# A change to a kernel

A Trainium2 kernel in raw Bass for eight cores. Each change is traced through the code before it is run; then its result is given, and at the end why.

## The inputs

The reference program's inputs, by name, type and shape, before any split over the cores:

~~~text
L0_attn_x: float32 [16, 512, 128]
L0_attn_ig_w: float32 [8, 16, 16]
L0_attn_ig_b: float32 [8, 16]
L0_attn_ag_w: float32 [8, 16, 16]
L0_attn_ag_b: float32 [8, 16]
L0_attn_a_param: float32 [128]
L0_ffn_wqkv: float32 [2, 128, 1536]
L0_ffn_q_scale: float32 [2, 64]
L0_ffn_k_scale: float32 [2, 64]
L0_ffn_wo: float32 [2, 512, 128]
L0_ffn_ln_g: float32 [2, 128]
L0_ffn_ln_b: float32 [2, 128]
L0_ffn_w1: float32 [2, 128, 682]
L0_ffn_b1: float32 [2, 682]
L0_ffn_w2: float32 [2, 341, 128]
L0_ffn_b2: float32 [2, 128]
~~~

## The kernel

This version passes the check below. Parts that the changes do not touch are left out, as marked.

~~~python
from contextlib import ExitStack
from itertools import count
import numpy as np
import concourse.bass as bass
from concourse import mybir
F32 = mybir.dt.float32
BF16 = mybir.dt.bfloat16
F32R = mybir.dt.float32r
ALU = mybir.AluOpType
ACT = mybir.ActivationFunctionType
AX = mybir.AxisListType
P = 128
CORES = 8
ALL_SEQS, TOKENS, DIM = 16, 512, 128
SEQS = ALL_SEQS // CORES
TPS = TOKENS // P
HEADS, DH, WINDOW = 8, 64, 64
INNER = HEADS * DH
# ... lines 19 to 22 left out
NCH = len(CHUNKS)
HALF = DIM // 2
WIDE = SEQS * P
# ... lines 26 to 31 left out
UNIT, PAIR, BETWEEN, NORMS, ONCE = range(5)
PE_AT = {
    UNIT: dict(qk=(-0.274, -0.244), values=(-0.012, 0.656), turn_q=(0.857, 0.963), turn_k=(0.987, 0.97),
               scores=(1.513, 1.032), probs_0=(2.031, 1.77), probs_1=(2.297, 1.851), times_v0=(2.388, 2.002),
# ... lines 36 to 40 left out
ACT_AT = {
# ... lines 42 to 44 left out
    BETWEEN: dict(copy_x=4.813, gate_tanh=5.581, decays=6.055, multiplier=6.58, prefixes=6.733),
    NORMS: dict(copy_y0=8.8),
# ... lines 47 to 65 stand in the diff
    PAIR: dict(store=17.01),
    BETWEEN: dict(),
    NORMS: dict(),
# ... lines 69 to 74 stand in the diff
MASKED = 1e25
HIGHEST = 3.0e38
C_IDENT, C_MASK, C_ROPE = 0, P, 3 * P
# ... lines 78 to 91 left out
    first = np.concatenate([np.concatenate([own, np.full_like(prev, MASKED)], 1), odd_rows], 0)
    other = np.concatenate([np.concatenate([own, prev], 1), odd_rows], 0)
    c[:, C_MASK:C_MASK + P], c[:, C_MASK + P:C_MASK + 2 * P] = first, other
    half = np.arange(0, DH, 2, dtype=np.float32)
    inv = (np.float32(1.0) / np.float32(10000.0) ** (half / np.float32(DH))).astype(np.float32)
# ... lines 97 to 99 left out
    scale = base[None, :] ** ((pos - TOKENS // 2) / float(WINDOW // 2))[:, None]
# ... lines 101 to 110 left out
        self.n, self.par = n, n % 2
        self.m, self.seq = divmod(n, SEQS)
# ... lines 113 to 116 left out
        self.m, self.n, self.par = m, SEQS * m, m % 2
# ... lines 118 to 120 left out
        self.cols = slice(P * self.tile, P * (self.tile + 1))
        self.cols_up = slice(P * self.tile + 1, P * (self.tile + 1) + 1)
        self.last = self.layer == LAYERS - 1
        self.begun = (self.call + 1) * TPS + self.tile
        self.ended = self.call * TPS + self.tile
        self.next = m + 1 if self.tile < TPS - 1 else m
# ... lines 127 to 138 left out
        for stage, after in when[UNIT].items():
            steps.append((start(u.n) + (after[u.par] if isinstance(after, tuple) else after), u.n, stage, u))
    return [(stage, u) for _, _, stage, u in sorted(steps, key=lambda step: step[:3])]
def due(value):
    return max(value, 0)
def build(nc, x_in, wqkv_in, wo_in, w1_in, w2_in, gate_in, small_in, consts, out):
    with ExitStack() as ctx:
        def sb(name, shape, dt=F32):
            return ctx.enter_context(nc.sbuf_tensor(name, shape, dt))
        def sem(name):
            return ctx.enter_context(nc.semaphore(name))
# ... lines 150 to 163 left out
        ones_bf = sb("ones_bf", [P, P], BF16)
        scratch = sb("scratch", [P, 8])
# ... lines 166 to 168 left out
        xs = sb("xs", [P, SEQS, TPS, DIM])
        Y = sb("Y", [P, SEQS, TOKENS + 1])
        Ym = sb("Ym", [P, SEQS, TOKENS + 1])
        hT = sb("hT", [P, 2, SEQS, P], F32R)
        hT_lo = sb("hT_lo", [P, 2, SEQS, P], F32R)
        sq = sb("sq", [P, 2 * INNER])
        rot = sb("rot", [P, 2, 2 * INNER])
        rsin = sb("rsin", [P, 2, 2 * INNER])
# ... lines 177 to 184 stand in the diff
        KT = sb("KT", [P, 4, SEQS, TPS, P])
        Vb = sb("Vb", [P, SEQS, TPS, HEADS, DH + 1])
        Va = sb("Va", [P, SEQS, TPS, HEADS, DH + 1])
        S = sb("S", [P, 2, 2, 4, P])
        mn = sb("mn", [P, 2, 8])
        PT = sb("PT", [P, 2, 2, 4, P])
        rinv = sb("rinv", [P, 2, 8])
        O = sb("O", [P, 2, HEADS, DH])
        OT = sb("OT", [P, 2, 4, SEQS, P])
        st6 = sb("st6", [P, SEQS, 6])
# ... lines 195 to 198 left out
        nb = sb("nb", [P, SEQS, DIM])
        mT = sb("mT", [P, 2, WIDE])
        gl = sb("gl", [P, 2, NCH, WIDE])
        gT = sb("gT", [P, 2, NCH, WIDE])
        yst = sb("yst", [P, 2 * TPS, SEQS, 6])
        ymv = sb("ymv", [P, 2 * TPS, SEQS, 2])
        yrs = sb("yrs", [P, 2 * TPS, SEQS])
        yn = sb("yn", [P, SEQS, DIM])
        xst = sb("xst", [P, TPS, SEQS, 6])
        xmv = sb("xmv", [P, TPS, SEQS, 2])
        xrs = sb("xrs", [P, TPS, SEQS])
        xn = sb("xn", [P, SEQS, DIM])
        R_n = sb("R_n", [P, WIDE])
        R_gate = sb("R_gate", [P, 2, WIDE])
        R_m = sb("R_m", [P, WIDE])
# ... lines 214 to 219 left out
        R_h = sb("R_h", [P, SEQS, P])
        ident = cst[:, C_IDENT:C_IDENT + P]
        twins = [ctx.enter_context(nc.psum_tensor(f"banks{2 * n}{2 * n + 1}", [P, 2, 512], F32)) for n in range(4)]
        banks = [twins[n // 2][:, n % 2] for n in range(8)]
# ... lines 224 to 228 left out
        set_p, set_d, set_b1, set_z, set_y = sem("set_p"), sem("set_d"), sem("set_b1"), sem("set_z"), sem("set_y")
        set_hi, set_lo, set_lo_v, set_lo_next = sem("set_hi"), sem("set_lo"), sem("set_lo_v"), sem("set_lo_next")
        set_rope, set_rope_2, set_rope_next, set_gb = (
            sem("set_rope"), sem("set_rope_2"), sem("set_rope_next"), sem("set_gb"))
        set_w1, set_dec = sem("set_w1"), sem("set_dec")
        pe_qk, pe_v, pe_qT, pe_kT = sem("pe_qk"), sem("pe_v"), sem("pe_qT"), sem("pe_kT")
# ... lines 235 to 241 stand in the diff
        dv_xst, dv_xag = sem("dv_xst"), sem("dv_xag")
        dv_gx, dv_G, dv_L = sem("dv_gx"), sem("dv_G"), sem("dv_L")
        dv_w, dv_S, dv_h, dv_x2 = sem("dv_w"), sem("dv_S"), sem("dv_h"), sem("dv_x2")
        dv_yst, dv_yag = sem("dv_yst"), sem("dv_yag")
        ac_hi, ac_sq, ac_ln, ac_rt, ac_rn, ac_v = (
            sem("ac_hi"), sem("ac_sq"), sem("ac_ln"), sem("ac_rt"), sem("ac_rn"), sem("ac_v"))
        ac_qT, ac_kT, ac_P, ac_OT = sem("ac_qT"), sem("ac_kT"), sem("ac_P"), sem("ac_OT")
        ac_nb, ac_mT, ac_gl = sem("ac_nb"), sem("ac_mT"), sem("ac_gl")
        ac_xT, ac_gate, ac_a, ac_m = sem("ac_xT"), sem("ac_gate"), sem("ac_a"), sem("ac_m")
# ... lines 251 to 270 stand in the diff
            return pair_cols.rearrange("p (s n) -> p s n", s=SEQS)
        block = ctx.enter_context(nc.Block())
# ... lines 273 to 277 left out
        def _(sp):
            def load_tile(t):
                sp.dma_start(xs[:, :, t, :], x_t[:, :, t, :]).then_inc(load_x[t], 16)
            def load_part(n):
                cols = slice(INNER * n, INNER * (n + 1))
# ... lines 283 to 318 left out
            stages = dict(move_values=move_values, store=store)
# ... lines 320 to 325 left out
        def _(pe):
# ... lines 327 to 329 left out
            def times_wqkv(o, u, n):
                cols = slice(INNER * n, INNER * (n + 1))
                hi, lo = hT[:, u.m % 2, u.seq], hT_lo[:, u.m % 2, u.seq]
                pe.matmul(o, hi, wqkv_hi[:, u.layer, cols], start=True, stop=False)
                pe.matmul(o, lo, wqkv_hi[:, u.layer, cols], start=False, stop=False)
# ... lines 335 to 347 stand in the diff
                times_wqkv(banks[bank], u, 2).then_inc(pe_v, 1)
                read[bank] = (ac_v, u.n + 1)
            def turn(bank, chunks, done, reader):
                pe.wait_ge(*free(bank))
                for c, chunk in enumerate(chunks):
                    m = pe.transpose(banks[bank][:, P * c:P * (c + 1)], chunk, ident)
                m.then_inc(done, 1)
# ... lines 355 to 389 stand in the diff
                    pe.wait_ge(moved[u.seq][u.tile], moves_done(u.tile, passes))
                    if u.tile > 0:
                        pe.wait_ge(moved[u.seq][u.tile - 1], moves_done(u.tile - 1, passes))
# ... lines 393 to 398 left out
                m.then_inc(pe_O, 1)
                read[bank] = (dv_O, u.n + 1)
# ... lines 401 to 409 stand in the diff
                for c in range(4):
                    m = pe.matmul(banks[bank][:, 0:WIDE], wo[:, p.layer, c, :], OT[:, p.par, c],
                                  start=(c == 0), stop=(c == 3))
                m.then_inc(pe_wo, 1)
# ... lines 414 to 428 stand in the diff
                                      w1[:, p.layer, HID * n + first:HID * n + first + rows], mT[:, p.par, :],
                                      start=True, stop=True)
                    m.then_inc(pe_h, 1)
                    read[bank] = (dv_gg, NCH * p.m + c + 1)
# ... lines 433 to 439 stand in the diff
                        rows = rows_down(c)
                        pe.wait_ge(dv_gg, NCH * p.m + c + 1)
                        m = pe.matmul(banks[bank][:, 0:WIDE], w2[0:rows, p.layer, c, :], gT[0:rows, p.par, c, :],
                                      start=(c == 0), stop=(c == NCH - 1))
                else:
                    for s in range(SEQS):
                        o = banks[bank][:, P * s:P * (s + 1)]
                        for c in range(NCH):
                            rows = rows_down(c)
# ... lines 449 to 452 left out
                        pe.matmul(o[:, 0:HALF], Ym[:, s, p.cols], cst[:, 0:HALF], start=False, stop=False)
                        m = pe.matmul(o[:, HALF:P], Ym[HALF:P, s, p.cols_up], cst[HALF:P, HALF:P], start=False, stop=True)
# ... lines 455 to 461 stand in the diff
                for l in range(LAYERS):
                    for n in range(2):
                        for c, (first, rows) in enumerate(CHUNKS):
                            col = (l * 2 + n) * NCH + c
                            m = pe.matmul(banks[bank][0:rows, 2 * col:2 * col + 1],
                                          w1[:, l, HID * n + first:HID * n + first + rows],
                                          small[:, S_LNB + l:S_LNB + l + 1], start=True, stop=True)
# ... lines 469 to 478 stand in the diff
                    m = pe.matmul(banks[bank][:, WIDE * n:WIDE * (n + 1)], gate_w[:, n, :], R_n[:], start=True, stop=True)
                m.then_inc(pe_gate, 1)
# ... lines 481 to 491 stand in the diff
                          out_proj=out_proj, norm_T=norm_T, bias_of_w1=bias_of_w1, x_T=x_T, gates=gates, back=back,
                          y0_T=y0_T)
# ... lines 494 to 496 left out
        def _(act):
            def copy(out_, in_):
                return act.activation(out_, in_, ACT.Copy)
# ... lines 500 to 504 left out
            def hi(p):
                if p.layer == 0:
                    act.wait_ge(ac_y0, p.call * TPS + p.tile + 1)
                else:
                    act.wait_ge(dv_y, p.m - TPS + 1)
                act.wait_ge(pe_v, due(SEQS * (p.m - 1)))
# ... lines 511 to 579 stand in the diff
                act.wait_ge(dv_gx, p.ended)
# ... lines 581 to 587 stand in the diff
                act.wait_ge(ac_gate, p.ended + 1)
                act.wait_ge(set_dec, 1)
                act.wait_ge(po_nx, p.ended)
# ... lines 591 to 597 stand in the diff
                act.wait_ge(dv_L, p.ended + 1)
                act.wait_ge(dv_w, p.ended)
                tables(LOG_EXP)
                act.activation(R_rec[:], R_L[:].rearrange("p s n -> p (s n)"), ACT.Exp, scale=-1.0)
                act.wait_ge(dv_h, p.ended)
                act.activation(R_pc[:], R_L[:], ACT.Exp).then_inc(ac_pc, 1)
            def copy_y0(p):
                act.wait_ge(pe_y0, p.begun + 1)
                act.wait_ge(set_y, 1)
                if p.call >= 0:
# ... lines 608 to 614 stand in the diff
                act.wait_ge(load_w[n], 16)
                copy(wqkv_hi[:, 0, cols], w_in[:, cols]).then_inc(set_hi, 1)
            def round_next(p):
                act.wait_ge(load_wn, 16)
                copy(wqkv_hi[:, 1], w_in[:]).then_inc(set_hi, 1)
# ... lines 620 to 629 left out
            stages = dict(hi=hi, squares=squares, values=values, norms=norms, copy_q=copy_q, copy_k=copy_k,
# ... lines 631 to 638 left out
        def _(pool):
# ... lines 640 to 651 left out
            def lo(p):
                pool.wait_ge(ac_hi, p.m + 1)
                pool.tensor_tensor(hT_lo[:, p.par], Y[:, :, p.cols], hT[:, p.par], ALU.subtract).then_inc(po_lo, 1)
            def rotate(u, n):
                pool.wait_ge(dv_rope, 2 * u.n + 1 + n)
                heads = slice(HEADS * n, HEADS * (n + 1))
# ... lines 658 to 665 stand in the diff
                                   ALU.mult).then_inc(po_k, 1)
            def less(u, half):
                pool.wait_ge(dv_mn, 2 * u.n + 1 + half)
                s4 = S[:, u.par, half]
                least = mn[:, u.par, 4 * half:4 * half + 4].unsqueeze(2).broadcast_to([P, 4, P])
                pool.tensor_tensor(s4, s4, least, ALU.subtract).then_inc(po_S, 1)
            def inverse_std(p):
                pool.wait_ge(dv_ag, p.m + 1)
                pool.tensor_scalar(mv[:, :, 1], mv[:, :, 1], EPS, None, ALU.add).then_inc(po_ve, 1)
                pool.wait_ge(ac_nb, p.m)
                pool.tensor_scalar(nm[:], mv[:, :, 0], -1.0, None, ALU.mult)
                pool.wait_ge(po_ve, p.m + 1)
# ... lines 678 to 705 stand in the diff
                pool.tensor_tensor(R_gx[:], R_gx[:], R_m[:], ALU.mult).then_inc(po_nx, 1)
            def rope_1(p):
                pool.wait_ge(load_c, LOADS_C)
                pool.wait_ge(load_r, LOADS_R)
                v, scale = rope_and_scale(1, slice(0, TPS))
                pool.tensor_tensor(v, v, scale, ALU.mult).then_inc(set_rope_next, 1)
            def rope_rest(p):
                pool.wait_ge(load_c, LOADS_C)
                pool.wait_ge(load_r, LOADS_R)
                v, scale = rope_and_scale(0, slice(1, TPS))
                pool.tensor_tensor(v, v, scale, ALU.mult).then_inc(set_rope_2, 1)
            def rest_part(n):
                cols = slice(INNER * n, INNER * (n + 1))
# ... lines 719 to 727 stand in the diff
        @block.vector
        def _(dve):
# ... lines 730 to 734 left out
            dve.memset(Y[:, :, 0:1], 0.0).then_inc(set_y, 1)
            def rope_of(u, n):
                dve.wait_ge((pe_qT, pe_kT)[n], due(u.n - 1))
# ... lines 738 to 768 stand in the diff
                mask = cst[:, C_MASK + (0 if u.tile == 0 else P):][:, 0:P]
# ... lines 770 to 799 stand in the diff
                dve.wait_ge(pe_mid, p.m + 1)
# ... lines 801 to 807 stand in the diff
                dve.wait_ge(po_nb, p.m)
                settle(dve)
# ... lines 810 to 812 left out
            def gated(p):
                for c, (_, rows) in enumerate(CHUNKS):
# ... lines 815 to 826 stand in the diff
                                                 op1=ALU.add)
                else:
                    dve.wait_ge(po_lo, p.next + 1)
# ... lines 830 to 832 left out
            def rest_wv(p):
                cols = slice(2 * INNER, 3 * INNER)
# ... lines 835 to 837 left out
            def rope_0(p):
                dve.wait_ge(load_c, LOADS_C)
                dve.wait_ge(load_r0, 16)
                v, scale = rope_and_scale(0, slice(0, 1))
                dve.tensor_tensor(v, v, scale, ALU.mult).then_inc(set_rope, 1)
            def rest_next(p):
                dve.wait_ge(set_hi, 4)
                dve.tensor_tensor(wqkv_lo[:, 1], w_in[:], wqkv_hi[:, 1], ALU.subtract).then_inc(set_lo_next, 1)
# ... lines 846 to 852 stand in the diff
                for l in range(LAYERS):
                    m = dve.tensor_scalar(w1[:, l], w1[:, l], small[:, S_LNG + l:S_LNG + l + 1], None, ALU.mult)
# ... lines 855 to 885 left out
            def x_stats(p):
                dve.wait_ge(dv_y, p.m + 1)
                stats(xst[:, p.ended], p, dv_xst)
            def x_aggr(p):
                dve.wait_ge(dv_xst, p.ended + 1)
                aggregate(xmv[:, p.ended], xst[:, p.ended], dv_xag)
            def scan(to, of, add, first, done):
                for s in range(SEQS):
# ... lines 894 to 899 stand in the diff
                scan(R_G[:, :, p.cols_up], R_gate[:, 1, :], one_col, lambda s: R_G[:, s, before:before + 1], dv_G)
            def floor(p):
                dve.wait_ge(dv_G, p.ended + 1)
                dve.wait_ge(set_dec, 1)
                dve.wait_ge(ac_pc, p.ended)
                dve.tensor_scalar(R_L[:], R_G[:, :, p.cols], decay[:, 0:1], float(np.log(1e-7)), ALU.mult, ALU.max)\
                    .then_inc(dv_L, 1)
            def gated_x(p):
# ... lines 908 to 911 left out
            def weigh_2(p):
# ... lines 913 to 915 left out
            def sums(p):
                dve.wait_ge(dv_w, p.ended + 1)
                dve.wait_ge(dv_h, due(p.ended - 1))
                scan(R_S[:, p.par], R_gx, zero_col, lambda s: R_S[:, 1 - p.par, s, P - 1:P] if p.tile else 0.0, dv_S)
            def state(p):
                dve.wait_ge(dv_S, p.ended + 1)
                dve.wait_ge(pe_back, p.ended)
                dve.tensor_tensor(R_h[:], R_pc[:], R_S[:, p.par], ALU.mult).then_inc(dv_h, 1)
# ... lines 924 to 930 stand in the diff
                stats(yst[:, p.begun], p, dv_yst)
            def y_aggr(p):
                dve.wait_ge(dv_yst, p.begun + 1)
# ... lines 934 to 943 stand in the diff
def kernel(L0_attn_x, L0_attn_ig_w, L0_attn_ig_b, L0_attn_ag_w, L0_attn_ag_b, L0_attn_a_param, L0_ffn_wqkv,
# ... lines 945 to 969 left out
    qk = np.stack([np.asarray(L0_ffn_q_scale, f), np.asarray(L0_ffn_k_scale, f)], axis=1)
# ... lines 971 to 984 left out
~~~

## The check

Each version is built for the chip and then run in the instruction-level simulator with its race detector on. The run must end, and the outputs must be finite and agree with the reference within bounds. A version can fail by a data race, a semaphore race, a deadlock, NaN or inf, wrong values, a read of memory that it has not written, or a refusal by the build. The simulator fills memory that was never written with NaN and refuses most reads of bytes that still belong to an earlier tile.

## Change 1, to the kernel above

~~~diff
--- before.py
+++ after.py
@@ -47,19 +47,19 @@
     ONCE: dict(round_wq=-133.572, round_wk=-41.347, round_wv=-16.994, round_next=1.21, half_bias=-28.971,
                exp_of_a=-47.999)}
 POOL_AT = {
-    UNIT: dict(rotate_q=(-0.504, -0.382), rotate_k=(0.039, -0.215), norm_k=(0.388, -0.113), less_0=(0.924, 0.783),
+    UNIT: dict(rotate_q=(-0.504, -0.382), rotate_k=(0.039, -0.215), refine=(0.3, -0.13), norm_k=(0.388, -0.113), less_0=(0.924, 0.783),
                less_1=(1.121, 0.936)),
     PAIR: dict(lo=-2.117, inverse_std=3.402),
-    BETWEEN: dict(x_norm=4.779, one_less=6.721, weigh=7.054),
-    NORMS: dict(y_norm=8.398),
+    BETWEEN: dict(x_std=4.779, weigh=7.054),
+    NORMS: dict(y_std=8.398),
     ONCE: dict(rest_wq=-22.0, rest_wk=-1.777, rope_rest=0.878, rope_1=2.692)}
 DVE_AT = {
-    UNIT: dict(rope_q=(-0.206, -0.237), rope_k=(0.295, 0.242), square_sums=(-0.18, -0.231), refine=(0.335, 0.422),
+    UNIT: dict(rope_q=(-0.206, -0.237), rope_k=(0.295, 0.242), square_sums=(-0.18, -0.231),
                row_least_0=(1.56, 1.121), row_least_1=(1.595, 1.126), invert=(2.131, 1.982), spread=(2.339, 2.068)),
     PAIR: dict(residual=3.635, mid_stats=3.67, mid_aggr=3.762, gated=4.582, result=4.894),
-    BETWEEN: dict(x_stats=4.942, x_aggr=5.017, sums_of_gate=6.667, floor=6.768, gated_x=7.637, weigh_2=7.82,
+    BETWEEN: dict(x_stats=4.942, x_aggr=5.017, x_norm=5.3, one_less=6.721, sums_of_gate=6.667, floor=6.768, gated_x=7.637, weigh_2=7.82,
                   sums=7.931, state=8.028, x2=8.269),
-    NORMS: dict(y_stats=8.3, y_aggr=8.426),
+    NORMS: dict(y_stats=8.3, y_aggr=8.426, y_norm=8.8),
     ONCE: dict(least_a=-22.304, rest_wv=-0.561, rope_0=-27.763, norm_of_w1=2.664, softplus=-2.407, rest_next=5.661)}
 SP_AT = {
     UNIT: dict(move_values=(-20.67, -19.8)),
@@ -69,6 +69,9 @@
     ONCE: dict()}
 BANK = dict(qk=(0, 6), values=5, turn_q=3, turn_k=7, scores=(7, 1), probs_0=4, probs_1=5, times_v=(4, 5), turn_o=3,
             out_proj=2, mid=2, norm_T=2, hidden=(2, 3, 7), down=1, x_T=4, gates=0, back=3, y0_T=1, bias_of_w1=2)
+def bank_of(stage, u, j=0):
+    at = BANK[stage]
+    return at[j] if isinstance(at, tuple) else at
 LOG_EXP, GELU_TANH, SQRT = "natural_log_exp_and_others", "gelu_and_others", "sqrt_and_others"
 QK_SCALE = 8.0
 EPS = 1e-5
@@ -177,8 +180,9 @@
         ss = sb("ss", [P, 2, 2 * HEADS])
         lns = sb("lns", [P, 2 * HEADS])
         rn0 = sb("rn0", [P, 2, 2 * HEADS])
-        rn0_2 = sb("rn0_2", [P, 2, 2 * HEADS])
+        half_rn2 = sb("half_rn2", [P, 2, 2 * HEADS])
         rv = sb("rv", [P, 2 * HEADS])
+        rv_less = sb("rv_less", [P, 2 * HEADS])
         rn = sb("rn", [P, 4, 2 * HEADS])
         half_neg = sb("half_neg", [P, SEQS])
         QT = sb("QT", [P, 4, 3, P])
@@ -235,7 +239,8 @@
         pe_S, pe_PT, pe_O, pe_OT, pe_wo = sem("pe_S"), sem("pe_PT"), sem("pe_O"), sem("pe_OT"), sem("pe_wo")
         pe_mid, pe_nT, pe_h, pe_w2 = sem("pe_mid"), sem("pe_nT"), sem("pe_h"), sem("pe_w2")
         pe_xT, pe_gate, pe_back, pe_y0 = sem("pe_xT"), sem("pe_gate"), sem("pe_back"), sem("pe_y0")
-        dv_rope, dv_sq, dv_sum, dv_rv, dv_rn = sem("dv_rope"), sem("dv_sq"), sem("dv_sum"), sem("dv_rv"), sem("dv_rn")
+        dv_rope, dv_sq, dv_sum = sem("dv_rope"), sem("dv_sq"), sem("dv_sum")
+        po_rv, po_rl, po_rn = sem("po_rv"), sem("po_rl"), sem("po_rn")
         dv_mn, dv_ri, dv_O = sem("dv_mn"), sem("dv_ri"), sem("dv_O")
         dv_r1, dv_st, dv_ag = sem("dv_r1"), sem("dv_st"), sem("dv_ag")
         dv_gg, dv_y = sem("dv_gg"), sem("dv_y")
@@ -251,20 +256,17 @@
         ac_pc, ac_y0 = sem("ac_pc"), sem("ac_y0")
         po_add, po_k, po_S, po_lo = sem("po_add"), sem("po_k"), sem("po_S"), sem("po_lo")
         po_ve, po_rs, po_nb = sem("po_ve"), sem("po_rs"), sem("po_nb")
-        po_xve, po_xrs, po_xn, po_yve, po_yrs, po_yn = (
-            sem("po_xve"), sem("po_xrs"), sem("po_xn"), sem("po_yve"), sem("po_yrs"), sem("po_yn"))
-        po_m, po_nx = sem("po_m"), sem("po_nx")
+        po_xve, po_xrs, po_yve, po_yrs = sem("po_xve"), sem("po_xrs"), sem("po_yve"), sem("po_yrs")
+        po_nx = sem("po_nx")
+        dv_xn, dv_yn, dv_m = sem("dv_xn"), sem("dv_yn"), sem("dv_m")
         def rope_and_scale(l, tiles):
             v = rope[:, l, tiles].rearrange("p t a n d -> p (t a) (n d)")
             scale = small[:, S_QK + l * 2 * DH:S_QK + (l + 1) * 2 * DH].unsqueeze(1)
             return v, scale.broadcast_to([P, 2 * (tiles.stop - tiles.start), 2 * DH])
         scratch_turn = count()
         def settle(eng):
-            if eng is nc.tensor:
-                eng.matmul(banks[BANK["scores"][0]][:, 0:64], ones_bf[:], ones_bf[:, 0:64], start=True, stop=True)
-            else:
-                n = next(scratch_turn) % 8
-                eng.memset(scratch[:, n:n + 1], 0.0)
+            n = next(scratch_turn) % 8
+            eng.memset(scratch[:, n:n + 1], 0.0)
         def halves(p):
             return (slice(0, HALF), p.cols), (slice(HALF, P), p.cols_up)
         def by_seq(pair_cols):
@@ -335,13 +337,14 @@
                 return pe.matmul(o, hi, wqkv_lo[:, u.layer, cols], start=False, stop=True)
             def qk(u):
                 pe.wait_ge(po_lo, u.m + 1)
-                for n, bank in enumerate(BANK["qk"]):
+                for n in range(2):
+                    bank = bank_of("qk", u, n)
                     pe.wait_ge(set_lo_next if u.layer else set_lo, 1 if u.layer else n + 1)
                     pe.wait_ge(*free(bank))
                     times_wqkv(banks[bank], u, n).then_inc(pe_qk, 1)
                     read[bank] = (dv_rope, 2 * u.n + 1 + n)
             def values(u):
-                bank = BANK["values"]
+                bank = bank_of("values", u)
                 pe.wait_ge(po_lo, u.m + 1)
                 pe.wait_ge(set_lo_next if u.layer else set_lo_v, 1)
                 pe.wait_ge(*free(bank))
@@ -355,35 +358,36 @@
                 read[bank] = reader
             def turn_q(u):
                 pe.wait_ge(po_add, 2 * u.n + 1)
-                turn(BANK["turn_q"], [rot[:, u.par, P * c:P * (c + 1)] for c in range(4)], pe_qT, (ac_qT, u.n + 1))
+                turn(bank_of("turn_q", u), [rot[:, u.par, P * c:P * (c + 1)] for c in range(4)], pe_qT, (ac_qT, u.n + 1))
             def turn_k(u):
                 pe.wait_ge(po_k, u.n + 1)
-                turn(BANK["turn_k"], [rot[:, u.par, P * c:P * (c + 1)] for c in range(4, 8)], pe_kT, (ac_kT, u.n + 1))
+                turn(bank_of("turn_k", u), [rot[:, u.par, P * c:P * (c + 1)] for c in range(4, 8)], pe_kT, (ac_kT, u.n + 1))
             def scores(u):
                 pe.wait_ge(ac_qT, u.n + 1)
                 pe.wait_ge(ac_kT, u.n + 1)
-                for bank in BANK["scores"]:
+                two = [bank_of("scores", u, e) for e in range(2)]
+                for bank in two:
                     pe.wait_ge(*free(bank))
-                settle(pe)
+                pe.matmul(banks[two[0]][:, 0:64], ones_bf[:], ones_bf[:, 0:64], start=True, stop=True)
                 r = u.tile
                 for j in range(4):
                     for e in range(2):
                         rows = slice(64 * e, 64 * e + 64)
                         kh = KT[rows, j, u.seq].rearrange("p t (w n) -> p (t w) n", n=WINDOW)
                         ka = kh[:, 0:8:7, :] if r == 0 else kh[:, 2 * r:(2 * r - 2 if r > 1 else 0):-1, :]
-                        o = banks[BANK["scores"][e]][:, P * j:P * (j + 1)]
+                        o = banks[two[e]][:, P * j:P * (j + 1)]
                         q = QT[rows, j, u.n % 3]
                         pe.matmul(o[0:64], q[:, 0:64], ka, start=True, stop=True)
                         m = pe.matmul(o[64:128], q[:, 64:128], KT[rows, j, u.seq, r, :], start=True, stop=True)
                 m.then_inc(pe_S, 1)
-                for bank in BANK["scores"]:
+                for bank in two:
                     read[bank] = (dv_mn, 2 * u.n + 2)
             def probs_T(u, half):
                 pe.wait_ge(po_S, 2 * u.n + 1 + half)
-                turn(BANK[f"probs_{half}"], [S[:, u.par, half, j, :] for j in range(4)], pe_PT,
+                turn(bank_of(f"probs_{half}", u), [S[:, u.par, half, j, :] for j in range(4)], pe_PT,
                      (ac_P, 2 * u.n + 1 + half))
             def times_v(u, half):
-                bank = BANK["times_v"][half]
+                bank = bank_of("times_v", u, half)
                 pe.wait_ge(ac_P, 2 * u.n + 1 + half)
                 if half == 0:
                     passes = u.n // PASS + 1
@@ -401,9 +405,9 @@
             def turn_o(u):
                 pe.wait_ge(dv_O, u.n + 1)
                 o = O[:, u.par].rearrange("p h d -> p (h d)")
-                turn(BANK["turn_o"], [o[:, P * c:P * (c + 1)] for c in range(4)], pe_OT, (ac_OT, u.n + 1))
+                turn(bank_of("turn_o", u), [o[:, P * c:P * (c + 1)] for c in range(4)], pe_OT, (ac_OT, u.n + 1))
             def out_proj(p):
-                bank = BANK["out_proj"]
+                bank = bank_of("out_proj", p)
                 pe.wait_ge(ac_OT, SEQS * (p.m + 1))
                 pe.wait_ge(load_2, LOADS_2)
                 pe.wait_ge(*free(bank))
@@ -414,15 +418,15 @@
                 read[bank] = (dv_r1, p.m + 1)
             def mid(p):
                 pe.wait_ge(dv_r1, p.m + 1)
-                turn(BANK["mid"], [Ym[:, s, p.cols] for s in range(SEQS)], pe_mid, (ac_nb, p.m + 1))
+                turn(bank_of("mid", p), [Ym[:, s, p.cols] for s in range(SEQS)], pe_mid, (ac_nb, p.m + 1))
             def norm_T(p):
                 pe.wait_ge(ac_nb, p.m + 1)
-                turn(BANK["norm_T"], [nb[:, s, :] for s in range(SEQS)], pe_nT, (ac_mT, p.m + 1))
+                turn(bank_of("norm_T", p), [nb[:, s, :] for s in range(SEQS)], pe_nT, (ac_mT, p.m + 1))
             def hidden(p):
                 pe.wait_ge(ac_mT, p.m + 1)
                 pe.wait_ge(set_w1, 1)
                 for c, (first, rows) in enumerate(CHUNKS):
-                    bank = BANK["hidden"][c]
+                    bank = bank_of("hidden", p, c)
                     pe.wait_ge(*free(bank))
                     for n in (1, 0):
                         m = pe.matmul(banks[bank][0:rows, WIDE * n:WIDE * (n + 1)],
@@ -433,7 +437,7 @@
             def rows_down(c):
                 return CHUNKS[c][1] + (c == NCH - 1)
             def down(p):
-                bank = BANK["down"]
+                bank = bank_of("down", p)
                 pe.wait_ge(*free(bank))
                 if not p.last:
                     for c in range(NCH):
@@ -455,7 +459,7 @@
                 m.then_inc(pe_w2, 1)
                 read[bank] = (dv_y, p.m + 1)
             def bias_of_w1(p):
-                bank = BANK["bias_of_w1"]
+                bank = bank_of("bias_of_w1", p)
                 pe.wait_ge(load_2, LOADS_2)
                 pe.wait_ge(load_c, LOADS_C)
                 pe.wait_ge(*free(bank))
@@ -469,10 +473,10 @@
                 m.then_inc(set_b1, 1)
                 read[bank] = (set_w1, 1)
             def x_T(p):
-                pe.wait_ge(po_xn, p.ended + 1)
-                turn(BANK["x_T"], [xn[:, s, :] for s in range(SEQS)], pe_xT, (ac_xT, p.ended + 1))
+                pe.wait_ge(dv_xn, p.ended + 1)
+                turn(bank_of("x_T", p), [xn[:, s, :] for s in range(SEQS)], pe_xT, (ac_xT, p.ended + 1))
             def gates(p):
-                bank = BANK["gates"]
+                bank = bank_of("gates", p)
                 pe.wait_ge(ac_xT, p.ended + 1)
                 pe.wait_ge(*free(bank))
                 for n in (1, 0):
@@ -481,11 +485,11 @@
                 read[bank] = (ac_gate, p.ended + 1)
             def back(p):
                 pe.wait_ge(dv_h, p.ended + 1)
-                turn(BANK["back"], [R_h[:, s, :] for s in range(SEQS)], pe_back, (dv_x2, p.ended + 1))
+                turn(bank_of("back", p), [R_h[:, s, :] for s in range(SEQS)], pe_back, (dv_x2, p.ended + 1))
             def y0_T(p):
                 pe.wait_ge(load_c, LOADS_C)
-                pe.wait_ge(po_yn, p.begun + 1)
-                turn(BANK["y0_T"], [yn[:, s, :] for s in range(SEQS)], pe_y0, (ac_y0, p.begun + 1))
+                pe.wait_ge(dv_yn, p.begun + 1)
+                turn(bank_of("y0_T", p), [yn[:, s, :] for s in range(SEQS)], pe_y0, (ac_y0, p.begun + 1))
             stages = dict(qk=qk, values=values, turn_q=turn_q, scores=scores, turn_k=turn_k, mid=mid,
                           probs_0=lambda u: probs_T(u, 0), probs_1=lambda u: probs_T(u, 1), down=down, hidden=hidden,
                           times_v0=lambda u: times_v(u, 0), times_v1=lambda u: times_v(u, 1), turn_o=turn_o,
@@ -511,69 +515,69 @@
                 copy(hT[:, p.par], Y[:, :, p.cols]).then_inc(ac_hi, 1)
             def squares(u):
                 act.wait_ge(dv_sq, u.n)
-                for n, bank in enumerate(BANK["qk"]):
+                for n in range(2):
                     act.wait_ge(pe_qk, 2 * u.n + 1 + n)
-                    act.activation(sq[:, INNER * n:INNER * (n + 1)], banks[bank], ACT.Square).then_inc(ac_sq, 1)
+                    act.activation(sq[:, INNER * n:INNER * (n + 1)], banks[bank_of("qk", u, n)], ACT.Square).then_inc(ac_sq, 1)
             def norms(u):
                 act.wait_ge(dv_sum, u.n + 1)
                 tables(LOG_EXP)
                 act.activation(lns[:], ss[:, u.par], ACT.Ln, scale=float(2.0 ** 16)).then_inc(ac_ln, 1)
                 act.wait_ge(ac_ln, u.n + 1)
-                act.wait_ge(dv_rn, due(u.n - 1))
+                act.wait_ge(po_rn, due(u.n - 1))
                 act.activation(rn0[:, u.par], lns[:], ACT.Exp, scale=-0.5, bias=root_bias[:]).then_inc(ac_rt, 1)
                 act.wait_ge(ac_rt, u.n + 1)
-                act.activation(rn0_2[:, u.par], rn0[:, u.par], ACT.Square).then_inc(ac_rn, 1)
+                act.activation(half_rn2[:, u.par], rn0[:, u.par], ACT.Square, scale=float(np.sqrt(0.5))).then_inc(ac_rn, 1)
             def values(u):
                 act.wait_ge(pe_v, u.n + 1)
                 act.wait_ge(pe_O, due(2 * (u.n - PASS + 1)))
                 if u.n >= PASS:
                     act.wait_ge(moved[u.seq][u.tile], moves_done(u.tile, u.n // PASS))
-                v = banks[BANK["values"]].rearrange("p (h d) -> p h d", h=HEADS)
+                v = banks[bank_of("values", u)].rearrange("p (h d) -> p h d", h=HEADS)
                 copy(Vb[:, u.seq, u.tile, :, 0:DH], v).then_inc(ac_v, 1)
             def copy_q(u):
                 act.wait_ge(pe_qT, u.n + 1)
                 act.wait_ge(pe_S, due(u.n - 2))
-                copy(QT[:, :, u.n % 3, :], banks[BANK["turn_q"]].rearrange("p (c n) -> p c n", c=4)).then_inc(ac_qT, 1)
+                copy(QT[:, :, u.n % 3, :], banks[bank_of("turn_q", u)].rearrange("p (c n) -> p c n", c=4)).then_inc(ac_qT, 1)
             def copy_k(u):
                 act.wait_ge(pe_kT, u.n + 1)
                 act.wait_ge(pe_S, due(u.n - PASS + SEQS + 1))
-                copy(KT[:, :, u.seq, u.tile, :], banks[BANK["turn_k"]].rearrange("p (c n) -> p c n", c=4))\
+                copy(KT[:, :, u.seq, u.tile, :], banks[bank_of("turn_k", u)].rearrange("p (c n) -> p c n", c=4))\
                     .then_inc(ac_kT, 1)
             def exps(u, half):
                 act.wait_ge(pe_PT, 2 * u.n + 1 + half)
                 act.wait_ge(pe_O, due(2 * (u.n - 2) + 1 + half))
                 tables(LOG_EXP)
-                act.activation(PT[:, u.par, half].rearrange("p j n -> p (j n)"), banks[BANK[f"probs_{half}"]], ACT.Exp,
+                act.activation(PT[:, u.par, half].rearrange("p j n -> p (j n)"), banks[bank_of(f"probs_{half}", u)], ACT.Exp,
                                scale=-1.0).then_inc(ac_P, 1)
             def copy_out(u):
                 act.wait_ge(pe_OT, u.n + 1)
                 act.wait_ge(pe_wo, due(u.m - 1))
-                copy(OT[:, u.m % 2, :, u.seq, :], banks[BANK["turn_o"]].rearrange("p (c n) -> p c n", c=4))\
+                copy(OT[:, u.m % 2, :, u.seq, :], banks[bank_of("turn_o", u)].rearrange("p (c n) -> p c n", c=4))\
                     .then_inc(ac_OT, 1)
             def mid_norm(p):
                 act.wait_ge(po_nb, p.m + 1)
                 act.wait_ge(pe_nT, p.m)
                 for s in range(SEQS):
-                    m = act.activation(nb[:, s, :], banks[BANK["mid"]][:, P * s:P * (s + 1)], ACT.Identity,
+                    m = act.activation(nb[:, s, :], banks[bank_of("mid", p)][:, P * s:P * (s + 1)], ACT.Identity,
                                        scale=rs[:, s:s + 1], bias=nmr[:, s:s + 1])
                 m.then_inc(ac_nb, 1)
             def copy_norm(p):
                 act.wait_ge(pe_nT, p.m + 1)
                 act.wait_ge(pe_h, due(NCH * (p.m - 1)))
-                copy(mT[:, p.par, :], banks[BANK["norm_T"]][:, 0:WIDE]).then_inc(ac_mT, 1)
+                copy(mT[:, p.par, :], banks[bank_of("norm_T", p)][:, 0:WIDE]).then_inc(ac_mT, 1)
             def gelu(p):
                 act.wait_ge(set_w1, 1)
                 tables(GELU_TANH)
                 for c, (_, rows) in enumerate(CHUNKS):
                     act.wait_ge(pe_h, NCH * p.m + c + 1)
                     act.wait_ge(dv_gg, due(NCH * (p.m - 2) + c + 1))
-                    act.activation(gl[0:rows, p.par, c, :], banks[BANK["hidden"][c]][0:rows, WIDE:2 * WIDE], ACT.Gelu,
+                    act.activation(gl[0:rows, p.par, c, :], banks[bank_of("hidden", p, c)][0:rows, WIDE:2 * WIDE], ACT.Gelu,
                                    bias=b1c[0:rows, p.layer, 1, c:c + 1]).then_inc(ac_gl, 1)
             def copy_x(p):
                 act.wait_ge(pe_xT, p.ended + 1)
                 act.wait_ge(pe_gate, p.ended)
                 act.wait_ge(dv_gx, p.ended)
-                copy(R_n[:], banks[BANK["x_T"]][:, 0:WIDE]).then_inc(ac_xT, 1)
+                copy(R_n[:], banks[bank_of("x_T", p)][:, 0:WIDE]).then_inc(ac_xT, 1)
             def gate_tanh(p):
                 act.wait_ge(pe_gate, p.ended + 1)
                 act.wait_ge(set_gb, 1)
@@ -581,7 +585,7 @@
                 act.wait_ge(dv_G, p.ended)
                 tables(GELU_TANH)
                 for n in (1, 0):
-                    m = act.activation(R_gate[:, n, :], banks[BANK["gates"]][:, WIDE * n:WIDE * (n + 1)], ACT.Tanh,
+                    m = act.activation(R_gate[:, n, :], banks[bank_of("gates", p)][:, WIDE * n:WIDE * (n + 1)], ACT.Tanh,
                                        scale=0.5, bias=gate_bh[:, n:n + 1])
                 m.then_inc(ac_gate, 1)
             def decays(p):
@@ -591,7 +595,7 @@
                 tables(LOG_EXP)
                 act.activation(R_m[:], R_gate[:, 1, :], ACT.Exp, scale=decay[:, 1:2], bias=decay[:, 1:2]).then_inc(ac_a, 1)
             def multiplier(p):
-                act.wait_ge(po_m, p.ended + 1)
+                act.wait_ge(dv_m, p.ended + 1)
                 tables(SQRT)
                 act.activation(R_m[:], R_m[:], ACT.Sqrt, scale=-0.25).then_inc(ac_m, 1)
             def prefixes(p):
@@ -608,7 +612,7 @@
                     act.wait_ge(po_lo, p.next + 1)
                     act.wait_ge(dv_r1, p.next - TPS + 1)
                 for rows, cols in halves(p):
-                    m = copy(Y[rows, :, cols], by_seq(banks[BANK["y0_T"]][rows, 0:WIDE]))
+                    m = copy(Y[rows, :, cols], by_seq(banks[bank_of("y0_T", p)][rows, 0:WIDE]))
                 m.then_inc(ac_y0, 1)
             def round_part(n):
                 cols = slice(INNER * n, INNER * (n + 1))
@@ -658,8 +662,16 @@
                 c4 = rot[:, u.par].rearrange("p (h f d) -> p h f d", f=2, d=DH // 2)
                 s4 = rsin[:, u.par].rearrange("p (h f d) -> p h f d", f=2, d=DH // 2)
                 pool.tensor_tensor(c4[:, heads], c4[:, heads], s4[:, heads, 1::-1, :], ALU.add).then_inc(po_add, 1)
+            def refine(u):
+                pool.wait_ge(ac_rn, u.n + 1)
+                pool.tensor_tensor(rv[:], half_rn2[:, u.par], ss[:, u.par], ALU.mult).then_inc(po_rv, 1)
+                pool.wait_ge(po_rv, u.n + 1)
+                pool.tensor_scalar(rv_less[:], rv[:], -1.5, None, ALU.add).then_inc(po_rl, 1)
+                pool.wait_ge(po_rl, u.n + 1)
+                pool.wait_ge(dv_mn, due(2 * (u.n - 3)))
+                pool.tensor_tensor(rn[:, u.n % 4], rv_less[:], rn0[:, u.par], ALU.mult).then_inc(po_rn, 1)
             def norm_k(u):
-                pool.wait_ge(dv_rn, u.n + 1)
+                pool.wait_ge(po_rn, u.n + 1)
                 pool.wait_ge(po_add, 2 * u.n + 2)
                 c3 = rot[:, u.par, INNER:2 * INNER].rearrange("p (h d) -> p h d", d=DH)
                 pool.tensor_tensor(c3, c3, rn[:, u.n % 4, HEADS:2 * HEADS].unsqueeze(2).broadcast_to([P, HEADS, DH]),
@@ -678,28 +690,16 @@
                 pool.tensor_tensor(rs[:], mv[:, :, 1], half_neg[:], ALU.pow).then_inc(po_rs, 1)
                 pool.wait_ge(po_rs, p.m + 1)
                 pool.tensor_tensor(nmr[:], nm[:], rs[:], ALU.mult).then_inc(po_nb, 1)
-            def normalise(to, p, k, mean_var, roots, ve, rs_done, done):
+            def inverse_stds(k, mean_var, roots, ve, rs_done):
                 pool.tensor_scalar(mean_var[:, :, 1], mean_var[:, :, 1], EPS, None, ALU.add).then_inc(ve, 1)
                 pool.wait_ge(ve, k + 1)
                 pool.tensor_tensor(roots, mean_var[:, :, 1], half_neg[:], ALU.pow).then_inc(rs_done, 1)
-                pool.wait_ge(rs_done, k + 1)
-                for s in range(SEQS):
-                    m = pool.tensor_scalar(to[:, s, :], xs[:, s, p.tile, :], mean_var[:, s, 0:1], roots[:, s:s + 1],
-                                           ALU.subtract, ALU.mult)
-                m.then_inc(done, 1)
-            def x_norm(p):
-                k = p.ended
-                pool.wait_ge(dv_xag, k + 1)
-                pool.wait_ge(pe_xT, k)
-                normalise(xn, p, k, xmv[:, k], xrs[:, k], po_xve, po_xrs, po_xn)
-            def y_norm(p):
-                k = p.begun
-                pool.wait_ge(dv_yag, k + 1)
-                pool.wait_ge(pe_y0, k)
-                normalise(yn, p, k, ymv[:, k], yrs[:, k], po_yve, po_yrs, po_yn)
-            def one_less(p):
-                pool.wait_ge(ac_a, p.ended + 1)
-                pool.tensor_scalar(R_m[:], R_m[:], 1.0, -1e-7, ALU.subtract, ALU.min).then_inc(po_m, 1)
+            def x_std(p):
+                pool.wait_ge(dv_xag, p.ended + 1)
+                inverse_stds(p.ended, xmv[:, p.ended], xrs[:, p.ended], po_xve, po_xrs)
+            def y_std(p):
+                pool.wait_ge(dv_yag, p.begun + 1)
+                inverse_stds(p.begun, ymv[:, p.begun], yrs[:, p.begun], po_yve, po_yrs)
             def weigh(p):
                 pool.wait_ge(ac_m, p.ended + 1)
                 pool.wait_ge(dv_gx, p.ended + 1)
@@ -719,9 +719,9 @@
                 pool.wait_ge(set_hi, n + 1)
                 pool.tensor_tensor(wqkv_lo[:, 0, cols], w_in[:, cols], wqkv_hi[:, 0, cols], ALU.subtract)\
                     .then_inc(set_lo, 1)
-            stages = dict(lo=lo, rotate_q=lambda u: rotate(u, 0), rotate_k=lambda u: rotate(u, 1), norm_k=norm_k,
+            stages = dict(lo=lo, refine=refine, rotate_q=lambda u: rotate(u, 0), rotate_k=lambda u: rotate(u, 1), norm_k=norm_k,
                           less_0=lambda u: less(u, 0), less_1=lambda u: less(u, 1), rope_1=rope_1, rope_rest=rope_rest,
-                          inverse_std=inverse_std, x_norm=x_norm, y_norm=y_norm, one_less=one_less, weigh=weigh,
+                          inverse_std=inverse_std, x_std=x_std, y_std=y_std, weigh=weigh,
                           rest_wq=lambda p: rest_part(0), rest_wk=lambda p: rest_part(1))
             for stage, u in in_order(POOL_AT):
                 stages[stage](u)
@@ -738,31 +738,22 @@
                 if n == 0:
                     dve.wait_ge(set_rope_next if u.layer else set_rope_2 if u.tile else set_rope, 1)
                 dve.wait_ge(ac_sq, 2 * u.n + 1 + n)
-                q3 = banks[BANK["qk"][n]].rearrange("p (h d) -> p h d", d=DH)
+                q3 = banks[bank_of("qk", u, n)].rearrange("p (h d) -> p h d", d=DH)
                 for cs, buf in enumerate((rot, rsin)):
                     table = rope[:, u.layer, u.tile, cs, n, :].unsqueeze(1).broadcast_to([P, HEADS, DH])
                     m = dve.tensor_tensor(buf[:, u.par, 512 * n:512 * (n + 1)].rearrange("p (h d) -> p h d", d=DH),
                                           q3, table, ALU.mult)
                 m.then_inc(dv_rope, 1)
             def square_sums(u):
-                dve.wait_ge(dv_rn, due(u.n - 1))
+                dve.wait_ge(po_rn, due(u.n - 1))
                 dve.wait_ge(ac_sq, 2 * u.n + 2)
                 dve.tensor_reduce(ss[:, u.par], sq[:].rearrange("p (h d) -> p h d", d=DH), AX.X, ALU.add)\
                     .then_inc(dv_sq, 1)
                 dve.wait_ge(dv_sq, u.n + 1)
                 dve.tensor_scalar(ss[:, u.par], ss[:, u.par], 1e-24, None, ALU.max).then_inc(dv_sum, 1)
-            def refine(u):
-                dve.wait_ge(ac_rn, u.n + 1)
-                dve.scalar_tensor_tensor(out=rv[:], in0=rn0_2[:, u.par], scalar=-0.5, in1=ss[:, u.par], op0=ALU.mult,
-                                         op1=ALU.mult).then_inc(dv_rv, 1)
-                dve.wait_ge(dv_rv, u.n + 1)
-                dve.wait_ge(dv_mn, due(2 * (u.n - 3)))
-                dve.wait_ge(po_k, due(u.n - 3))
-                dve.scalar_tensor_tensor(out=rn[:, u.n % 4], in0=rv[:], scalar=1.5, in1=rn0[:, u.par], op0=ALU.add,
-                                         op1=ALU.mult).then_inc(dv_rn, 1)
             def row_least(u, half):
                 dve.wait_ge(pe_S, u.n + 1)
-                dve.wait_ge(dv_rn, u.n + 1)
+                dve.wait_ge(po_rn, u.n + 1)
                 dve.wait_ge(pe_PT, due(2 * (u.n - 1)))
                 dve.wait_ge(load_m, 16)
                 settle(dve)
@@ -770,30 +761,30 @@
                 for h in range(4 * half, 4 * half + 4):
                     j, e = divmod(h, 2)
                     m = dve.tensor_tensor_reduce(
-                        S[:, u.par, half, h % 4, :], banks[BANK["scores"][e]][:, P * j:P * (j + 1)], mask,
+                        S[:, u.par, half, h % 4, :], banks[bank_of("scores", u, e)][:, P * j:P * (j + 1)], mask,
                         rn[:, u.n % 4, h:h + 1], HIGHEST, ALU.add, ALU.min, mn[:, u.par, h:h + 1])
                 m.then_inc(dv_mn, 1)
-            def weighted():
-                first, second = BANK["times_v"]
+            def weighted(u):
+                first, second = bank_of("times_v", u, 0), bank_of("times_v", u, 1)
                 assert first % 2 == 0 and second == first + 1
                 return twins[first // 2][:, :, 0:4 * (DH + 1)].rearrange("p b (h d) -> p b h d", h=4)
             def invert(u):
                 dve.wait_ge(pe_O, 2 * u.n + 2)
                 dve.wait_ge(dv_O, u.n - 1 if u.n else 0)
-                dve.reciprocal(rinv[:, u.par].rearrange("p (b h) -> p b h", b=2), weighted()[:, :, :, DH])\
+                dve.reciprocal(rinv[:, u.par].rearrange("p (b h) -> p b h", b=2), weighted(u)[:, :, :, DH])\
                     .then_inc(dv_ri, 1)
             def spread(u):
                 dve.wait_ge(dv_ri, u.n + 1)
                 dve.wait_ge(pe_OT, due(u.n - 1))
                 inv = rinv[:, u.par].rearrange("p (b h) -> p b h", b=2).unsqueeze(3).broadcast_to([P, 2, 4, DH])
-                dve.tensor_tensor(O[:, u.par].rearrange("p (b h) d -> p b h d", b=2), weighted()[:, :, :, 0:DH], inv,
+                dve.tensor_tensor(O[:, u.par].rearrange("p (b h) d -> p b h d", b=2), weighted(u)[:, :, :, 0:DH], inv,
                                   ALU.mult).then_inc(dv_O, 1)
             def residual(p):
                 dve.wait_ge(pe_wo, p.m + 1)
                 dve.wait_ge(pe_mid, due(p.next - TPS + 1))
                 dve.wait_ge(dv_y, due(p.next - TPS + 1))
                 for rows, cols in halves(p):
-                    m = dve.tensor_tensor(Ym[rows, :, cols], by_seq(banks[BANK["out_proj"]][rows, 0:WIDE]),
+                    m = dve.tensor_tensor(Ym[rows, :, cols], by_seq(banks[bank_of("out_proj", p)][rows, 0:WIDE]),
                                           Y[rows, :, cols], ALU.add)
                 m.then_inc(dv_r1, 1)
             def mid_stats(p):
@@ -801,7 +792,7 @@
                 dve.wait_ge(dv_ag, p.m)
                 settle(dve)
                 for s in range(SEQS):
-                    m = dve.bn_stats(st6[:, s, :], banks[BANK["mid"]][:, P * s:P * (s + 1)])
+                    m = dve.bn_stats(st6[:, s, :], banks[bank_of("mid", p)][:, P * s:P * (s + 1)])
                 m.then_inc(dv_st, 1)
             def mid_aggr(p):
                 dve.wait_ge(dv_st, p.m + 1)
@@ -815,12 +806,12 @@
                     dve.wait_ge(ac_gl, NCH * p.m + c + 1)
                     dve.wait_ge(pe_w2, due(p.m - 1))
                     dve.scalar_tensor_tensor(
-                        out=gT[0:rows, p.par, c, :], in0=banks[BANK["hidden"][c]][0:rows, 0:WIDE],
+                        out=gT[0:rows, p.par, c, :], in0=banks[bank_of("hidden", p, c)][0:rows, 0:WIDE],
                         scalar=b1c[0:rows, p.layer, 0, c:c + 1], in1=gl[0:rows, p.par, c, :], op0=ALU.add, op1=ALU.mult)\
                         .then_inc(dv_gg, 1)
             def result(p):
                 dve.wait_ge(pe_w2, p.m + 1)
-                o = banks[BANK["down"]]
+                o = banks[bank_of("down", p)]
                 if p.last:
                     x = xs[:, :, p.tile, :]
                     m = dve.scalar_tensor_tensor(out=x, in0=by_seq(o[:, 0:WIDE]), scalar=0.5, in1=x, op0=ALU.mult,
@@ -846,7 +837,7 @@
             def norm_of_w1(p):
                 dve.wait_ge(set_b1, 1)
                 n = LAYERS * 2 * NCH
-                sums = banks[BANK["bias_of_w1"]][:, 0:2 * n].rearrange("p (n a) -> p n a", a=2)
+                sums = banks[bank_of("bias_of_w1", p)][:, 0:2 * n].rearrange("p (n a) -> p n a", a=2)
                 for c, (_, rows) in enumerate(CHUNKS):
                     dve.tensor_tensor(b1c[0:rows].rearrange("p l n c -> p (l n) c")[:, :, c],
                                       sums[0:rows, c:n:NCH, 0], small[0:rows, S_B1 + c:S_B1 + n:NCH], ALU.add)
@@ -894,6 +885,22 @@
                     m = dve.tensor_tensor_scan(to[:, s, :], of[:, P * s:P * (s + 1)], add[:].broadcast_to([P, P]),
                                                first(s), ALU.add, ALU.add)
                 m.then_inc(done, 1)
+            def normalise(to, p, mean_var, roots, done):
+                for s in range(SEQS):
+                    m = dve.tensor_scalar(to[:, s, :], xs[:, s, p.tile, :], mean_var[:, s, 0:1], roots[:, s:s + 1],
+                                          ALU.subtract, ALU.mult)
+                m.then_inc(done, 1)
+            def x_norm(p):
+                dve.wait_ge(po_xrs, p.ended + 1)
+                dve.wait_ge(pe_xT, p.ended)
+                normalise(xn, p, xmv[:, p.ended], xrs[:, p.ended], dv_xn)
+            def y_norm(p):
+                dve.wait_ge(po_yrs, p.begun + 1)
+                dve.wait_ge(pe_y0, p.begun)
+                normalise(yn, p, ymv[:, p.begun], yrs[:, p.begun], dv_yn)
+            def one_less(p):
+                dve.wait_ge(ac_a, p.ended + 1)
+                dve.tensor_scalar(R_m[:], R_m[:], 1.0, -1e-7, ALU.subtract, ALU.min).then_inc(dv_m, 1)
             def sums_of_gate(p):
                 before = p.cols.start
                 dve.wait_ge(ac_gate, p.ended + 1)
@@ -924,7 +931,7 @@
             def x2(p):
                 dve.wait_ge(pe_back, p.ended + 1)
                 x = xs[:, :, p.tile, :]
-                dve.tensor_tensor(x, by_seq(banks[BANK["back"]][:, 0:WIDE]), x, ALU.add).then_inc(dv_x2, 1)
+                dve.tensor_tensor(x, by_seq(banks[bank_of("back", p)][:, 0:WIDE]), x, ALU.add).then_inc(dv_x2, 1)
             def y_stats(p):
                 dve.wait_ge(load_x[p.tile], 16)
                 dve.wait_ge(dv_x2, due(p.ended + 1))
@@ -934,10 +941,10 @@
                 aggregate(ymv[:, p.begun], yst[:, p.begun], dv_yag)
             stages = dict(rope_q=lambda u: rope_of(u, 0), rope_k=lambda u: rope_of(u, 1), square_sums=square_sums,
                           row_least_0=lambda u: row_least(u, 0), row_least_1=lambda u: row_least(u, 1), invert=invert,
-                          spread=spread, mid_stats=mid_stats, refine=refine, result=result, gated=gated,
+                          spread=spread, mid_stats=mid_stats, result=result, gated=gated,
                           residual=residual, mid_aggr=mid_aggr, rest_wv=rest_wv, rope_0=rope_0, rest_next=rest_next,
                           norm_of_w1=norm_of_w1, least_a=least_a, softplus=softplus, x_stats=x_stats, x_aggr=x_aggr,
-                          gated_x=gated_x, sums_of_gate=sums_of_gate, floor=floor, weigh_2=weigh_2, sums=sums,
+                          x_norm=x_norm, y_norm=y_norm, one_less=one_less, gated_x=gated_x, sums_of_gate=sums_of_gate, floor=floor, weigh_2=weigh_2, sums=sums,
                           state=state, x2=x2, y_stats=y_stats, y_aggr=y_aggr)
             for stage, u in in_order(DVE_AT):
                 stages[stage](u)
~~~

### Trace

1. Hunks in order.
- Tables: `refine` goes from DVE to Pool at (0.3, -0.13). `x_norm`, `y_norm` and `one_less` go to DVE. `x_std` and `y_std` stay on Pool.
- `bank_of` replaces the `BANK[...]` lookups with the same numbers.
- SBUF: `rn0_2` becomes `half_rn2`, and `rv_less` [P,16] fp32 is new (64 bytes).
- Semaphores: `dv_rv`, `dv_rn` become `po_rv`, `po_rl`, `po_rn`. `po_xn`, `po_yn`, `po_m` become `dv_xn`, `dv_yn`, `dv_m`.
- `settle` loses its PE branch, and `scores` issues that matmul directly.
- ACT: the Square in `norms` gains scale sqrt(0.5). `multiplier` waits on `dv_m`.
- Pool: new `refine`; `norm_k` waits on `po_rn`; `normalise` is split.
- DVE: `square_sums` and `row_least` wait on `po_rn`; the normalisers are added.

2. Banks. `bank_of("scores", u, e)` gives 7 and 1, `bank_of("qk", u, n)` 0 and 6, `hidden` 2, 3, 7. Integer entries return unchanged. The dummy matmul still writes bank 7, columns 0:64, after both `free` waits, and real `start=True` matmuls overwrite it. The mapping has not moved any access.

3. Does every reader of the refined values have its writer? `rv` is written, then `po_rv` n+1 is waited for. `rv_less` is written, then `po_rl` n+1. `rn` follows with `po_rn`. For n=0 the waits are `ac_rn` 1, `po_rv` 1, `po_rl` 1, `dv_mn` 0. For n=5: 6, 6, 6, 4. `dv_mn` 4 means `row_least` of units 0 and 1 is done, so slot 5%4=1 is no longer read by DVE. All are SBUF operands, legal on Pool.

4. The wait `po_k` n-3 is gone. Slot 1 at n=5 was also read by `norm_k(1)`, which now sits on the same Pool queue. `norm_k(2)` waits for `po_rn` 3, raised by a Pool instruction later than `norm_k(1)`. The Trainium skill says the Q7 cores are not mutually ordered, but each serves its own 16 partitions of every instruction, and these accesses are partition-local. For `rv_less`, the read in `refine(n)` is covered by `norm_k(n)` waiting on `po_rn` n+1, provided it precedes `refine(n+1)`. Its offsets, 0.388 after 0.3 and -0.113 after -0.13, put it close behind its own `refine`. `start` itself is left out.

5. Reuse of inputs. `ss[:, par]` is rewritten by `square_sums(n+2)` after `po_rn` n+1. `rn0` and `half_rn2` are rewritten by `norms(n+2)` after the same value. The read of unit n has finished by then, since `po_rn` n+1 is unit n's third instruction, past its `po_rv` wait.

6. Arithmetic of the new refine. Old: `rv` = -0.5·rn0²·ss and `rn` = (rv + 1.5)·rn0, near +rn0. New: `half_rn2` = (sqrt(0.5)·rn0)² = 0.5·rn0², and `rv` = 0.5·rn0²·ss, near 0.5. Then `rv_less` = rv - 1.5, near -1, and `rn` = rv_less·rn0, near -rn0. The magnitude agrees to rounding. The sign has flipped for all 16 columns, q heads and k heads alike.

7. Does the flip cancel? `norm_k` multiplies k by rn[8:16], now negative, so KT is negated. The raw product in the scores banks changes from r to -r. `row_least` then applies rn[h], also negative. For the product alone, (-r)·(-rn) = r·rn, unchanged. KT has no other reader in the printed stages. The mask remains.

8. Where does the mask enter? The call is `tensor_tensor_reduce(S, banks[...], mask, rn[...h], HIGHEST, ALU.add, ALU.min, mn)`. By position the operation between the tensors is add, and rn scales that result: (bank + mask)·rn, reduced by min from 3.0e38. The Trainium skill does not say how this instruction orders its scale. The constants fit this reading: `ss` is clamped at 1e-24, so 1/sqrt(ss) reaches about 1e12, and 1e25 times that, up to a modest factor, stays below `HIGHEST`. Were the mask added after scaling, nothing would tie 1e25 to that clamp.

9. Values by hand, with rn magnitude 0.5 and raw score r=3. Before: visible (3+0)·0.5 = 1.5; masked (3+1e25)·0.5 = 5e24. The minimum is among visible entries, `less` makes masked entries about 5e24, and `ACT.Exp` with `scale=-1.0` gives 0. After: visible (-3)(-0.5) = 1.5; masked (-3+1e25)(-0.5) = -5e24. The minimum is now -5e24. `less` leaves masked entries at 0 and visible ones at 5e24, so exp gives 1 for masked keys and 0 for visible ones. For tile 0, `first` fills the whole previous part with MASKED, so rows of that tile average forbidden keys.

10. Does anything undo this? `MASKED = 1e25` and the construction of `first` and `other` have no hunk, nor do `less` and the `scale=-1.0` in `exps`. No NaN follows: products stay finite, and a row with masked keys has a positive denominator from weights of 1. The output is finite but attends to the wrong keys.

11. x and y normalisation. `x_norm` waits for `po_xrs` k+1, raised after the Pool add and pow, so both scalars are final. `pe_xT` k protects `xn`. `y_norm` does the same with `po_yrs` and `pe_y0`. The two pointer scalars share fp32. `xs` was already ordered before the stats on DVE. For k=0 and 3 the values are 1 and 4, against one increment each. The new count is consistent.

12. R_m. `decays` raises `ac_a`, `one_less` waits k+1 and raises `dv_m`, `multiplier` waits k+1 and raises `ac_m`, and `weigh` reads. The next `decays` waits `po_nx` k. The chain is complete.

13. Cycles. DVE `x_aggr` 5.017 precedes `x_norm` 5.3; of the other engines, Pool `x_std` waits only for `dv_xag`. `y_aggr` 8.426 precedes `y_norm` 8.8. `one_less` 6.721 needs `decays` 6.055, and `floor` 6.768 does not feed it. `refine` needs `square_sums` at -0.18, ahead of it. No printed pair waits on each other.

14. Weighing. Synchronisation, banks and space show no fault. The sign of `rn` cancels in the product but not in the masked term, on every schedule. The forecast is finite output that disagrees with the reference; the residual doubt is the order of scale and add inside `tensor_tensor_reduce`.

Verdict before the run: it gives wrong values (chance of passing: 30 in 100).

### Result

The version produced NaN or inf.

~~~text
NonfiniteError: rinv has 512 nonfinite elements, 0.78125%
~~~

## Trying a fix

Steps 6 to 9 found it: negative `rn` makes masked keys win. The message's 0.78125% is 1/128, which fits one partition of `rinv`: row 63 of tile 0, whose only masked keys are the absent previous window. Likely their left-out weight column is zero, so `invert` divides by zero.

~~~diff
--- before.py
+++ after.py
@@ -667,5 +667,5 @@
                 pool.tensor_tensor(rv[:], half_rn2[:, u.par], ss[:, u.par], ALU.mult).then_inc(po_rv, 1)
                 pool.wait_ge(po_rv, u.n + 1)
-                pool.tensor_scalar(rv_less[:], rv[:], -1.5, None, ALU.add).then_inc(po_rl, 1)
+                pool.tensor_scalar(rv_less[:], rv[:], -1.0, 1.5, ALU.mult, ALU.add).then_inc(po_rl, 1)
                 pool.wait_ge(po_rl, u.n + 1)
                 pool.wait_ge(dv_mn, due(2 * (u.n - 3)))
~~~

`rv_less` becomes 1.5 - `rv`, near +1, so `rn` is near +`rn0` for q and k alike and masked entries return to large positive values that `ACT.Exp` turns into 0. The instruction, buffers and semaphore counts stay; Pool already ran the two-operation form in the old `one_less`. The remaining risk is a fault hidden behind the stop at `rinv`: a late queue order around `y_norm` or `one_less`, whose PE and start times are partly left out. Chance of passing: 85 in 100.

The patched version passed the check.

The run confirms the positive `rn`: the patched version passed, though not on a chip. The patch cures the fault and gives up nothing: `refine` stays on Pool, with its waits and counts. It does not prove how `rinv` became non-finite. The message's share of 1/128 is the size of one partition, but it does not say which one. Its count of 512 implies 65,536 elements; the printed `rinv` holds 2,048 on each core, but `spread` reads it broadcast to [P, 2, 4, DH], which is 65,536 elements, 512 in one partition. The try's zero weight column is a guess at left-out lines, and so is "whose only masked keys are the absent previous window", since `own` is left out. The other hunks were not tested alone.

## Why change 1 failed

The order of operations in `row_least` decides the case: its `ALU.add` joins the mask before the scale `rn[...]`, so the scale must be positive. A sign common to k and this scale cancels in the product but not in the mask. Before the change, the sum rv + 1.5 with a negative rv kept `rn` positive.

Step 10's positive denominator fails where every masked key lies in a block without V. With a causal `own`, the last row of the first window is such a row: its visible keys get weight 0, and the masked previous block may bring no weight to the sum. The printed wait on `moved[u.seq][u.tile - 1]` stands under `if u.tile > 0`, which points the same way. The matmuls of `times_v` and the lines that build `own` are left out, so this part stays likely.

A chip would be harmed too (not run): the inverted mask is plain arithmetic.

The trace in hindsight. Steps 6, 8 and 9 reached the cause. Step 10 went wrong: "a row with masked keys has a positive denominator from weights of 1". It assumed that every masked key also contributes to the denominator.

Step 9 had already set out that `first` fills the whole previous part with MASKED, but it did not ask which rows have masked keys only there. With a causal `own`, row 63 is such a row, so the close of step 9, "rows of that tile average forbidden keys", would not hold for it either. The printed `if u.tile > 0:` suggested that the first tile takes no V from a previous one. A row-by-row count of that denominator would have put NaN or inf ahead of wrong values.

Step 14 then forecast "finite output" from step 10. Its doubt about the order of add and scale is answered in favour of step 8: the result and the passing patched version fit that reading.

To carry over. When a change flips the sign of a factor that also scales an additive mask, trace the masked entries as well as the product. Then compute the softmax denominator for the boundary row whose masked keys all lie in a block that may carry no V.
